# A change to a kernel

A Trainium2 kernel in raw Bass. Each change is traced through the code before it is run; then its result is given, and at the end why.

## The inputs

The reference program's inputs, by name, type and shape:

~~~text
L0_attn_x: float32 [32, 256, 128]
L0_attn_W_qkv: float32 [128, 384]
L0_attn_W_out: float32 [128, 128]
L0_ffn_router_w: float32 [8, 128]
L0_ffn_w1: float32 [128, 1536]
L0_ffn_w2: float32 [1536, 128]
~~~

## The kernel

This version passes the check below.

~~~python
from contextlib import ExitStack
import numpy as np
import concourse.bass as bass
from concourse import mybir
F32 = mybir.dt.float32
F32R = mybir.dt.float32r
ALU = mybir.AluOpType
ACT = mybir.ActivationFunctionType
AX = mybir.AxisListType
B, T, D = 32, 256, 128
P = 128
RT = T // P
BG = 2
TG = BG * RT
NTOK = TG * P
NG = B // BG
NT = B * RT
HEADS, HD = 16, 8
HALF = HD // 2
WIDTHS = [128] * 4 + [256] * 4
EXP = len(WIDTHS)
WTOT = sum(WIDTHS)
NC = WTOT // P
CQ = NC // TG
STAGE = NC // 2
PLACES = 2 * NC
DOWN_BEHIND = 9
EXPERT = [e for e, w_ in enumerate(WIDTHS) for _ in range(w_ // P)]
TOPK = 2
PAD = 96
PIECES = [(0, 2), (2, 4), (4, 6), (6, 8)]
PIECE_FROM = [sum(WIDTHS[:e0]) // P for e0, _ in PIECES]
PIECE_TO = [sum(WIDTHS[:e1]) // P for _, e1 in PIECES]
TINY = 1.2e-38
ROOT_CUT = 2e-19
KVW = D + HEADS
ROPE_BASE = 500000.0
EPS = 1e-5
SHIFT = 5
T_FIRST, T_LAST = -3, NG + SHIFT
class Step:
    def __init__(self, i, a, c, trips):
        self.i, self.a, self.c, self.trips = i, a, c, trips
    def __add__(self, k):
        return Step(self.i, self.a, self.c + k, self.trips)
    def __sub__(self, k):
        return self + (-k)
    def __mul__(self, k):
        return Step(self.i, self.a * k, self.c * k, self.trips)
    @property
    def last(self):
        return self.c + self.a * (self.trips - 1)
    @property
    def value(self):
        return self.i * self.a + self.c
def first(v):
    return v.c if isinstance(v, Step) else v
def last(v):
    return v.last if isinstance(v, Step) else v
def value(v):
    return v.value if isinstance(v, Step) else v
def due(v):
    assert (first(v) > 0) == (last(v) > 0)
    return first(v) > 0
def live(n):
    return first(n) >= 0 and last(n) < NG
def first_time(stream, n):
    return stream and not isinstance(n, Step) and n == 0
def done(n):
    if last(n) <= 0:
        return 0
    if first(n) >= NG:
        return NG
    assert first(n) >= 0 and last(n) <= NG
    return n
def pipeline(eng, iteration):
    for t in range(T_FIRST, T_LAST + 1):
        iteration(t, t % 2)
def constant_columns():
    inv = (1.0 / ROPE_BASE ** (np.arange(0, HD, 2, dtype=np.float32) / np.float32(HD))).astype(np.float32)
    ang = np.arange(T, dtype=np.float32)[:, None] * inv[None, :]
    cos, sin = np.cos(ang).astype(np.float32), np.sin(ang).astype(np.float32)
    col_f = np.arange(D) % HALF
    sign = np.where(np.arange(D) < D // 2, -1.0, 1.0).astype(np.float32)
    cos_k, sin_k = cos[:, col_f], sin[:, col_f] * sign
    swapped = (np.arange(D) + D // 2) % D
    scale = np.float32(HD ** -0.5)
    tok = (RT * np.arange(P)[None, :] + np.arange(RT)[:, None]).ravel()
    head_qk = (np.arange(D) % (D // 2)) // HALF
    head_v = np.arange(D) // HD
    parts = {
        "ident": np.eye(P),
        "expert": np.broadcast_to(np.arange(EXP)[None, :], (P, EXP)),
        "cos_q": cos_k[tok].T * scale,
        "sin_q": (sin_k[tok].T * scale)[swapped],
        "cos_k": cos_k.reshape(P, RT * D),
        "sin_k": sin_k.reshape(P, RT * D),
        "same_head": head_qk[:, None] == head_v[None, :],
        "in_head": head_qk[:, None] == np.arange(HEADS)[None, :],
    }
    where, at = {}, 0
    for name, v in parts.items():
        where[name] = (at, at + v.shape[1])
        at += v.shape[1]
    return np.concatenate([np.asarray(v, np.float32) for v in parts.values()], 1), where
CONST, WHERE = constant_columns()
def build(nc, x_in, wqkv, wout, router, w1, w2, const, out, rows):
    ctx = ExitStack()
    with ctx:
        def sb(name, shape, dt=F32):
            return ctx.enter_context(nc.sbuf_tensor(name, shape, dt))
        def sem(name):
            return ctx.enter_context(nc.semaphore(name))
        FFN = ("f1", "f2")
        STREAMS = ("f1", "at", "f2")
        x_sb = sb("x_sb", [P, NT, D])
        con = sb("con", [P, CONST.shape[1]])
        w1_hi = sb("w1_hi", [P, WTOT], F32R)
        w1_lo = sb("w1_lo", [P, WTOT], F32R)
        w2_hi = sb("w2_hi", [P, NC, D], F32R)
        w2_lo = sb("w2_lo", [P, NC, D], F32R)
        router_sb = sb("router_sb", [P, PAD])
        wq_hi, wq_lo = sb("wq_hi", [P, D], F32R), sb("wq_lo", [P, D], F32R)
        wkv_hi, wkv_lo = sb("wkv_hi", [P, 2 * D], F32R), sb("wkv_lo", [P, 2 * D], F32R)
        wout_sb = sb("wout_sb", [P, D])
        hid = sb("hid", [P, STAGE, NTOK])
        h_hi = sb("h_hi", [P, NC, NTOK], F32R)
        h_lo = sb("h_lo", [P, NC, NTOK], F32R)
        g_tok = {s: sb(f"g_tok_{s}", [P, EXP, TG]) for s in FFN}
        g_row = {s: sb(f"g_row_{s}", [EXP * TG, P]) for s in FFN}
        g_all = {s: sb(f"g_all_{s}", [P, EXP, NTOK]) for s in FFN}
        early = g_all["f2"][:].rearrange("p e t -> p (e t)")
        w1_raw, w2_raw = early[:, 0:WTOT], early[:, WTOT:2 * WTOT]
        wqkv_raw = early[:, 2 * WTOT:2 * WTOT + 3 * D]
        xn = {s: sb(f"xn_{s}", [P, TG, D]) for s in STREAMS}
        xT = sb("xT", [P, NTOK])
        xT = {s: xT for s in STREAMS}
        nx = {"f1": 2, "at": 1, "f2": 2}
        x_hi = {s: [sb(f"x_hi_{s}{u}", [P, NTOK], F32R) for u in range(nx[s])] for s in STREAMS}
        x_lo = {s: [sb(f"x_lo_{s}{u}", [P, NTOK], F32R) for u in range(nx[s])] for s in STREAMS}
        bn = {s: sb(f"bn_{s}", [P, TG, 6]) for s in STREAMS}
        mv = {s: sb(f"mv_{s}", [P, TG, 2]) for s in STREAMS}
        ve = {s: sb(f"ve_{s}", [P, TG]) for s in STREAMS}
        nm = {s: sb(f"nm_{s}", [P, TG]) for s in STREAMS}
        rstd = {s: sb(f"rstd_{s}", [P, TG]) for s in STREAMS}
        nbias = {s: sb(f"nbias_{s}", [P, TG]) for s in STREAMS}
        c_eps, c_mhalf, c_mone = sb("c_eps", [P, TG]), sb("c_mhalf", [P, TG]), sb("c_mone", [P, TG])
        ex = {s: sb(f"ex_{s}", [P, TG, EXP]) for s in FFN}
        prob = {s: sb(f"prob_{s}", [P, TG, EXP]) for s in FFN}
        odds = {s: sb(f"odds_{s}", [P, TG, EXP]) for s in FFN}
        best = {s: sb(f"best_{s}", [P, TG, 1 + EXP]) for s in FFN}
        which = {s: sb(f"which_{s}", [P, TG, EXP], mybir.dt.uint32) for s in FFN}
        chosen = {s: sb(f"chosen_{s}", [P, TG, TOPK, EXP]) for s in FFN}
        pick = {s: sb(f"pick_{s}", [P, TG, TOPK, EXP]) for s in FFN}
        tot = {s: sb(f"tot_{s}", [P, TG]) for s in FFN}
        rtot = {s: sb(f"rtot_{s}", [P, TG]) for s in FFN}
        cw = {s: sb(f"cw_{s}", [P, TG, TOPK]) for s in FFN}
        cwt = {s: sb(f"cwt_{s}", [P, TG, TOPK]) for s in FFN}
        root = {s: sb(f"root_{s}", [P, TG, TOPK]) for s in FFN}
        c_half, c_one, c_cut = sb("c_half", [P, TG, TOPK]), sb("c_one", [P, 1]), sb("c_cut", [P, 1])
        cw_sum = {s: sb(f"cw_sum_{s}", [P, 1]) for s in FFN}
        yT = sb("yT", [P, NTOK])
        qb, eq = sb("qb", [P, BG, T]), sb("eq", [P, BG, T])
        qf = sb("qf", [P, NTOK])
        ka, kb = sb("ka", [P, TG, D]), sb("kb", [P, TG, D])
        ek = kb
        kf = sb("kf", [P, TG, D])
        v_sb = sb("v_sb", [P, TG, D + 1])
        kvm = sb("kvm", [P, BG, KVW])
        den = sb("den", [P, TG, HEADS])
        rden = sb("rden", [P, TG, HEADS])
        attn = sb("attn", [P, TG, D])
        attnT = attn[:].rearrange("p k d -> p (k d)")
        def cc(name):
            a, b = WHERE[name]
            return con[:, a:b]
        ident = cc("ident")
        cos_q = cc("cos_q").unsqueeze(1).to_broadcast([P, BG, T])
        sin_q = cc("sin_q").unsqueeze(1).to_broadcast([P, BG, T])
        cos_k = cc("cos_k").rearrange("p (r d) -> p r d", r=RT)
        sin_k = cc("sin_k").rearrange("p (r d) -> p r d", r=RT)
        same_head = cc("same_head").unsqueeze(1).to_broadcast([P, BG, D])
        in_head = cc("in_head").unsqueeze(1).to_broadcast([P, BG, HEADS])
        expert = cc("expert").unsqueeze(1).unsqueeze(1).to_broadcast([P, TG, TOPK, EXP])
        bank = [ctx.enter_context(nc.psum_tensor(f"bank{i}", [P, 512], F32)) for i in range(8)]
        tp = bank[0]
        hp = bank[1:3]
        yp = {"f1": bank[3], "f2": bank[4]}
        a0, a1, a2 = bank[5:8]
        q_sum = a0[:].rearrange("p (b t) -> p b t", b=BG)
        s_load = [sem(f"s_load{u}") for u in range(2)]
        s_w1, s_w2, s_ident, s_con, s_wqkv, s_router, s_wout = (
            sem(n) for n in ("s_w1", "s_w2", "s_ident", "s_con", "s_wqkv", "s_router", "s_wout"))
        s_store = sem("s_store")
        s_gate = sem("s_gate")
        s_gate_sp = sem("s_gate_sp")
        s_w1hi, s_w1lo, s_w2hi, s_w2lo, s_wa_hi, s_wa_lo = (
            sem(n) for n in ("s_w1hi", "s_w1lo", "s_w2hi", "s_w2lo", "s_wa_hi", "s_wa_lo"))
        s_zero, s_pconst, s_set, s_floor = sem("s_zero"), sem("s_pconst"), sem("s_set"), sem("s_floor")
        def per(name, keys):
            return {s: sem(f"s_{name}_{s}") for s in keys}
        s_bn = per("bn", STREAMS)
        s_mv = per("mv", STREAMS)
        s_ve = per("ve", STREAMS)
        s_rstd = per("rstd", STREAMS)
        s_nb = per("nb", STREAMS)
        s_xn = per("xn", STREAMS)
        s_t = per("t", STREAMS)
        s_xT = per("xT", STREAMS)
        s_hi = per("hi", STREAMS)
        s_lo = per("lo", STREAMS)
        s_logit = per("logit", FFN)
        s_ex = per("ex", FFN)
        s_odds = per("odds", FFN)
        s_prob = per("prob", FFN)
        s_best = per("best", FFN)
        s_which = per("which", FFN)
        s_tot = per("tot", FFN)
        s_rtot = per("rtot", FFN)
        s_cw = per("cw", FFN)
        s_cwt = per("cwt", FFN)
        s_chosen = per("chosen", FFN)
        s_root = per("root", FFN)
        s_pick = per("pick", FFN)
        s_gt = per("gt", FFN)
        s_ct = per("ct", FFN)
        s_gr = per("gr", FFN)
        s_gd = per("gd", FFN)
        s_ga = {s: [sem(f"s_ga_{s}{h}") for h in range(len(PIECES))] for s in FFN}
        s_p1 = per("p1", FFN)
        s_z = per("z", FFN)
        s_sq = per("sq", FFN)
        s_hhi = per("hhi", FFN)
        s_hlo = per("hlo", FFN)
        s_p2 = per("p2", FFN)
        s_yT = per("yT", FFN)
        s_y = per("y", FFN)
        s_x = per("x", FFN)
        names = "q qa qb xq eq qf kv ka kb v xk ek kf state kvm kvs nd den rden attn at atT y x2".split()
        A = {n: sem(f"s_a_{n}") for n in names}
        other = {"f1": "f2", "f2": "f1"}
        off = {"f1": 0, "f2": SHIFT}
        def turns(s, t):
            return done(t + 1 + (1 if s == "f2" else 0) - off[other[s]])
        def alone(s, t):
            return not live(t + 1 - SHIFT) if s == "f1" else not live(t + 2)
        def lonely(s, n):
            return n < SHIFT if s == "f1" else n >= NG - 1 - SHIFT
        def aside(s, n):
            return lonely(s, n) and ((SHIFT - n) % 2 == 1 if s == "f1" else (NG - SHIFT - n) % 2 == 0)
        def y_bank(s, n):
            return yp[other[s] if aside(s, n) else s]
        def chunks(t, place, behind=0):
            out = []
            for s, start in (("f1", 0), ("f2", NC)):
                for back in range(2):
                    k = place + PLACES * back - start - behind
                    step = 2 if alone(s, t - back) else 1
                    n = t - back + 1 - off[s]
                    if live(n) and k % step == 0 and 0 <= k // step < NC:
                        out.append((s, n, k // step, back))
            return out
        x_dram = x_in.rearrange("b (p r) d -> p b (r d)", r=RT)
        o_dram = out.rearrange("b (p r) d -> p b (r d)", r=RT)
        x_rows = x_sb[:].rearrange("p (b r) d -> p b (r d)", r=RT)
        block = ctx.enter_context(nc.Block())
        @block.sync
        def _(sp):
            def load(n, u):
                g, before = value(n), value((n - u) * 8)
                if due((n - u) * 8):
                    sp.wait_ge(s_load[u], before)
                    sp.sem_inc(s_gate_sp, 1)
                sp.dma_start(x_rows[:, bass.ds(g * BG, BG), :], x_dram[:, bass.ds(g * BG, BG), :]) \
                    .then_inc(s_load[u], 16)
            def load_pairs(n, trips):
                with sp.Fori(0, trips) as i:
                    for u in range(2):
                        load(Step(i, 2, n + u, trips), u)
            def broadcast(s, n):
                if not live(n):
                    return
                made, read, written = value(n + 1), value(n * 16), value(n * 16 + 16)
                used = [value(n * NC - (NC - c)) for c in PIECE_TO]
                sp.wait_ge(s_gr[s], made)
                sp.sem_inc(s_gate_sp, 1)
                if due(n):
                    for arrived in s_ga[s]:
                        sp.wait_ge(arrived, read)
                        sp.sem_inc(s_gate_sp, 1)
                sp.dma_start(rows[s].rearrange("e (k p) -> (e k) p", k=TG), g_row[s][:]).then_inc(s_gd[s], 16)
                sp.wait_ge(s_gd[s], written)
                sp.sem_inc(s_gate_sp, 1)
                if s == "f2" and not due(n):
                    sp.wait_ge(s_w1lo, 1)
                    sp.wait_ge(s_w2lo, 1)
                    sp.wait_ge(s_wa_lo, 1)
                for k, (e0, e1) in enumerate(PIECES):
                    if due(n):
                        sp.wait_ge(s_z[s], used[k])
                        sp.sem_inc(s_gate_sp, 1)
                    flat = rows[s][e0:e1].rearrange("e t -> (e t)").unsqueeze(0)
                    sp.dma_start(g_all[s][:, e0:e1, :].rearrange("p e t -> p (e t)"),
                                 flat.to_broadcast([P, (e1 - e0) * NTOK])).then_inc(s_ga[s][k], 16)
            def store(n):
                if not live(n):
                    return
                g, final = value(n), value(n + 1)
                sp.wait_ge(s_x["f2"], final)
                sp.sem_inc(s_gate_sp, 1)
                sp.dma_start(o_dram[:, bass.ds(g * BG, BG), :], x_rows[:, bass.ds(g * BG, BG), :]) \
                    .then_inc(s_store, 16)
            def iteration(t, par):
                broadcast("f2", t + 1 - SHIFT)
                broadcast("f1", t + 2)
                if first_time(True, t + 2):
                    load_pairs(4, 3)
                if first_time(True, t + 1):
                    load_pairs(10, NG // 2 - 5)
                if alone("f2", t - 2):
                    store(t - 1 - SHIFT)
                if not alone("f2", t - 1):
                    store(t - SHIFT)
            first_part = WHERE["expert"][1]
            load(0, 0)
            sp.dma_start(w1_raw, w1).then_inc(s_w1, 16)
            load(1, 1)
            sp.dma_start(con[:, first_part:], const[:, first_part:]).then_inc(s_con, 16)
            sp.dma_start(w2_raw.rearrange("p (c d) -> p c d", c=NC), w2.rearrange("(c p) d -> p c d", p=P)) \
                .then_inc(s_w2, 16)
            load(2, 0)
            sp.dma_start(wqkv_raw, wqkv).then_inc(s_wqkv, 16)
            sp.dma_start(wout_sb[:], wout).then_inc(s_wout, 16)
            load(3, 1)
            pipeline(sp, iteration)
            sp.wait_ge(s_store, NG * 16)
        @block.tensor
        def _(pe):
            mm = nc.tensor.matmul
            def tp_free(t, pos):
                n = [done(m + (pos > k)) for k, m in
                     enumerate((t + 2, t + 1 - SHIFT, t - 1, t + 2 - SHIFT, t + 2))]
                if due(n[0]):
                    pe.wait_ge(s_ex["f1"], value(n[0]))
                if due(n[1]):
                    pe.wait_ge(s_gr["f2"], value(n[1]))
                if due(n[2]):
                    pe.wait_ge(s_xT["at"], value(n[2]))
                if due(n[3]):
                    pe.wait_ge(s_ex["f2"], value(n[3]))
                if due(n[4]):
                    pe.wait_ge(s_gr["f1"], value(n[4]))
            def transpose(s, n, t, pos):
                if not live(n):
                    return
                pe.wait_ge(s_xn[s], value(n + 1))
                tp_free(t, pos)
                for k in range(TG):
                    i = nc.tensor.transpose(tp[:, k * P:(k + 1) * P], xn[s][:, k, :], ident)
                i.then_inc(s_t[s], 1)
            def weight_rows(s, n, t, pos):
                if not live(n):
                    return
                pe.wait_ge(s_gt[s], value(n + 1))
                tp_free(t, pos)
                nc.tensor.transpose(tp[0:EXP * TG, 0:P], g_tok[s][:].rearrange("p e k -> p (e k)"), ident) \
                    .then_inc(s_ct[s], 1)
            def logits(s, n):
                if not live(n):
                    return
                pe.wait_ge(s_xT[s], value(n + 1))
                if first_time(s == "f1", n):
                    pe.wait_ge(s_router, 16)
                for k in range(TG):
                    i = mm(tp[:, k * P:k * P + PAD], xT[s][:, k * P:(k + 1) * P], router_sb[:], start=True, stop=True)
                i.then_inc(s_logit[s], 1)
            def up(s, n, c, t, par):
                u = (par + 1 + off[s]) % 2
                if c == 0:
                    pe.wait_ge(s_lo[s], value(n + 1))
                    if first_time(s == "f1", n):
                        pe.wait_ge(s_w1lo, 1)
                if c < 2:
                    m = turns(s, t) * NC
                    if due(m):
                        pe.wait_ge(s_z[other[s]], value(m))
                m = n * NC + max(c - 1, 0)
                if due(m):
                    pe.wait_ge(s_z[s], value(m))
                w = slice(c * P, (c + 1) * P)
                o = hp[c % 2][:]
                mm(o, w1_hi[:, w], x_hi[s][u][:], start=True, stop=False)
                mm(o, w1_hi[:, w], x_lo[s][u][:], start=False, stop=False)
                mm(o, w1_lo[:, w], x_hi[s][u][:], start=False, stop=True).then_inc(s_p1[s], 1)
            def down(s, n, c):
                pe.wait_ge(s_hlo[s], value(n * NC + c + 1))
                if c == 0:
                    two_banks = n <= SHIFT if s == "f1" else n > NG - SHIFT
                    if two_banks and n >= 2:
                        pe.wait_ge(s_x[s], n - 1)
                    elif s == "f2" and aside(s, n):
                        pe.wait_ge(s_x["f1"], NG)
                    elif not two_banks and n >= 1:
                        pe.wait_ge(s_x[s], n)
                    if s == "f2" and n == 0:
                        pe.wait_ge(s_x["f1"], SHIFT)
                    if first_time(s == "f1", n):
                        pe.wait_ge(s_w2lo, 1)
                o = y_bank(s, n)[:]
                mm(o, w2_hi[:, c, :], h_hi[:, c, :], start=(c == 0), stop=False)
                mm(o, w2_hi[:, c, :], h_lo[:, c, :], start=False, stop=False)
                i = mm(o, w2_lo[:, c, :], h_hi[:, c, :], start=False, stop=(c == NC - 1))
                if c % CQ == CQ - 1:
                    i.then_inc(s_p2[s], 1)
            def back(s, n):
                if not live(n):
                    return
                pe.wait_ge(s_yT[s], value(n + 1))
                o = y_bank(s, n)
                for k in range(TG):
                    i = nc.tensor.transpose(o[:, k * D:(k + 1) * D], yT[:, k * P:(k + 1) * P], ident)
                i.then_inc(s_y[s], 1)
            def quarter(t, j, par):
                for place in range(CQ * j, CQ * (j + 1)):
                    for s, n, c, ago in chunks(t, place):
                        up(s, n, c, t - ago, (par + ago) % 2)
                    for s, n, c, ago in chunks(t, place, DOWN_BEHIND):
                        down(s, n, c)
            def split_product(o, parts):
                for k, (a, b) in enumerate(parts):
                    i = mm(o, a, b, start=(k == 0), stop=(k == len(parts) - 1))
                return i
            def q(n):
                if not live(n):
                    return
                pe.wait_ge(s_lo["at"], value(n + 1))
                if first_time(True, n):
                    pe.wait_ge(s_wa_lo, 1)
                if due(n):
                    pe.wait_ge(A["attn"], value(n))
                hi, lo = x_hi["at"][0][:], x_lo["at"][0][:]
                split_product(a0[:], [(wq_hi[:], hi), (wq_hi[:], lo), (wq_lo[:], hi)]).then_inc(A["q"], 1)
            def kv(n, b):
                if not live(n):
                    return
                if b == 0:
                    if due(n):
                        pe.wait_ge(A["x2"], value(n))
                else:
                    if due(n):
                        pe.wait_ge(A["atT"], value(n))
                for r in range(RT):
                    c = slice((b * RT + r) * P, (b * RT + r + 1) * P)
                    hi, lo = x_hi["at"][0][:, c], x_lo["at"][0][:, c]
                    i = split_product((a2, a1)[b][:, r * 2 * D:(r + 1) * 2 * D],
                                      [(hi, wkv_hi[:]), (lo, wkv_hi[:]), (hi, wkv_lo[:])])
                i.then_inc(A["kv"], 1)
            def state(n):
                if not live(n):
                    return
                pe.wait_ge(A["kf"], value(n + 1))
                pe.wait_ge(A["qf"], value(n + 1))
                if first_time(True, n):
                    pe.wait_ge(s_set, 1)
                pe.wait_ge(A["v"], value(n * BG + BG))
                for b in range(BG):
                    for r in range(RT):
                        k = b * RT + r
                        i = mm(a1[:, b * 2 * D:b * 2 * D + D + 1], kf[:, k, :], v_sb[:, k, :],
                               start=(r == 0), stop=(r == RT - 1))
                i.then_inc(A["state"], 1)
            def attend(n):
                if not live(n):
                    return
                pe.wait_ge(A["kvs"], value(n + 1))
                for b in range(BG):
                    for r in range(RT):
                        k = b * RT + r
                        i = mm((a2, a0)[b][:, r * 2 * D:r * 2 * D + KVW], qf[:, k * P:(k + 1) * P],
                               kvm[:, b, :], start=True, stop=True)
                i.then_inc(A["nd"], 1)
            def attn_transpose(n):
                if not live(n):
                    return
                pe.wait_ge(A["attn"], value(n + 1))
                for k in range(TG):
                    i = nc.tensor.transpose(a1[:, k * P:(k + 1) * P], attn[:, k, :], ident)
                i.then_inc(A["at"], 1)
            def out_proj(n):
                if not live(n):
                    return
                pe.wait_ge(A["atT"], value(n + 1))
                if first_time(True, n):
                    pe.wait_ge(s_wout, 16)
                for k in range(TG):
                    i = mm(a2[:, k * D:(k + 1) * D], attnT[:, k * P:(k + 1) * P], wout_sb[:], start=True, stop=True)
                i.then_inc(A["y"], 1)
            pe.wait_ge(s_ident, 16)
            def iteration(t, par):
                transpose("f1", t + 2, t, 0)
                quarter(t, 0, par)
                state(t - 2)
                logits("f1", t + 2)
                quarter(t, 1, par)
                weight_rows("f2", t + 1 - SHIFT, t, 1)
                attend(t - 2)
                quarter(t, 2, par)
                transpose("at", t - 1, t, 2)
                quarter(t, 3, par)
                attn_transpose(t - 2)
                if alone("f1", t - 1):
                    back("f1", t)
                if not alone("f2", t - 1):
                    back("f2", t - SHIFT)
                transpose("f2", t + 2 - SHIFT, t, 3)
                quarter(t, 4, par)
                out_proj(t - 2)
                q(t - 1)
                logits("f2", t + 2 - SHIFT)
                quarter(t, 5, par)
                weight_rows("f1", t + 2, t, 4)
                quarter(t, 6, par)
                kv(t - 1, 0)
                kv(t - 1, 1)
                quarter(t, 7, par)
                if alone("f2", t - 1):
                    back("f2", t - SHIFT)
                if not alone("f1", t):
                    back("f1", t + 1)
            pipeline(pe, iteration)
        @block.scalar
        def _(act):
            fn = nc.scalar.activation
            first_part = WHERE["expert"][1]
            act.dma_start(con[:, 0:first_part], const[:, 0:first_part]).then_inc(s_ident, 16)
            act.wait_ge(s_zero, 1)
            act.dma_start(router_sb[:, 0:EXP], router).then_inc(s_router, 16)
            def norm(s, n):
                if not live(n):
                    return
                act.wait_ge(s_nb[s], value(n + 1))
                if due(n):
                    act.wait_ge(s_t[s], value(n))
                for k in range(TG):
                    tile = x_sb[:, bass.ds(value(n * TG + k), 1), :].rearrange("p a d -> p (a d)")
                    i = fn(xn[s][:, k, :], tile, ACT.Identity, bias=nbias[s][:, k:k + 1], scale=rstd[s][:, k:k + 1])
                i.then_inc(s_xn[s], 1)
            def evacuate_x(s, n, t, pos):
                if not live(n):
                    return
                act.wait_ge(s_t[s], value(n + 1))
                for q, m in (("f1", t + 2), ("at", t - 1), ("f2", t + 2 - SHIFT)):
                    m = done(m + 1 if STREAMS.index(q) < pos else m)
                    if due(m):
                        act.wait_ge(s_lo[q], value(m))
                fn(xT[s][:], tp[:], ACT.Copy).then_inc(s_xT[s], 1)
            def exp_logits(s, n):
                if not live(n):
                    return
                act.wait_ge(s_logit[s], value(n + 1))
                if due(n):
                    act.wait_ge(s_odds[s], value(n))
                l = tp[:].rearrange("p (k e) -> p k e", k=TG)[:, :, 0:EXP]
                fn(ex[s][:], l, ACT.Exp, scale=-1.0).then_inc(s_ex[s], 1)
                if due(n):
                    act.wait_ge(s_prob[s], value(n))
                act.wait_ge(s_ex[s], value(n + 1))
                fn(odds[s][:], ex[s][:], ACT.Identity, bias=c_one[:, 0:1]).then_inc(s_odds[s], 1)
            def rows_of_weights(s, n):
                if not live(n):
                    return
                act.wait_ge(s_ct[s], value(n + 1))
                if due(n):
                    act.wait_ge(s_gd[s], value(n * 16))
                fn(g_row[s][:], tp[0:EXP * TG, 0:P], ACT.Relu, bias=c_cut[0:EXP * TG, 0:1]).then_inc(s_gr[s], 1)
            def squares(t, j):
                todo = [k for place in range(CQ * j, CQ * (j + 1)) for k in chunks(t, place)]
                for k in range(len(todo) + 1):
                    if k < len(todo):
                        s, n, c, ago = todo[k]
                        h = hid[:, c % STAGE, :]
                        act.wait_ge(s_z[s], value(n * NC + c + 1))
                        fn(h, h, ACT.Square).then_inc(s_sq[s], 1)
                    if k > 0:
                        s, n, c, ago = todo[k - 1]
                        if c % CQ == 0 or k == 1:
                            m = turns(s, t - ago) * TG + (c // CQ + 1 - TG)
                            if due(m):
                                act.wait_ge(s_p2[other[s]], value(m))
                            m = n * TG + (c // CQ + 1 - TG)
                            if due(m):
                                act.wait_ge(s_p2[s], value(m))
                        act.wait_ge(s_sq[s], value(n * NC + c + 1))
                        fn(h_hi[:, c, :], hid[:, c % STAGE, :], ACT.Copy).then_inc(s_hhi[s], 1)
            def copy_yT(s, n, t):
                if not live(n):
                    return
                act.wait_ge(s_p2[s], value(n * TG + TG))
                if due(n):
                    act.wait_ge(s_y[s], value(n))
                m = done(t - SHIFT + 1) if s == "f1" else done(t + 1)
                if due(m):
                    act.wait_ge(s_y[other[s]], value(m))
                fn(yT[:], y_bank(s, n)[:], ACT.Copy, scale=0.5).then_inc(s_yT[s], 1)
            def exp_q(n):
                if live(n):
                    act.wait_ge(A["xq"], value(n + 1))
                    fn(eq[:], q_sum, ACT.Exp, bias=minus_one[:, 0:1]).then_inc(A["eq"], 1)
            def exp_k(n):
                if live(n):
                    act.wait_ge(A["xk"], value(n + 1))
                    fn(ek[:], ka[:], ACT.Exp, bias=minus_one[:, 0:1]).then_inc(A["ek"], 1)
            def copy_v(n):
                if not live(n):
                    return
                for b in range(BG):
                    act.wait_ge(A["kb"], value(n * BG + b + 1))
                    if b == 0:
                        if due(n):
                            act.wait_ge(A["state"], value(n))
                    src = (a2, a1)[b][:].rearrange("p (r c) -> p r c", r=RT)[:, :, D:2 * D]
                    fn(v_sb[:, b * RT:(b + 1) * RT, 0:D], src, ACT.Copy).then_inc(A["v"], 1)
            def copy_attnT(n):
                if live(n):
                    act.wait_ge(A["at"], value(n + 1))
                    fn(attnT, a1[:], ACT.Copy).then_inc(A["atT"], 1)
            act.wait_ge(s_pconst, 1)
            def iteration(t, par):
                n1, n2, n2_last = t + 1, t + 1 - SHIFT, t - SHIFT
                evacuate_x("f1", t + 2, t, 0)
                squares(t - 1, 7)
                norm("at", t - 1)
                exp_logits("f1", t + 2)
                squares(t, 0)
                norm("f2", t + 2 - SHIFT)
                squares(t, 1)
                rows_of_weights("f2", n2)
                if not live(t - SHIFT):
                    norm("f1", t + 3)
                if alone("f1", t - 1):
                    copy_yT("f1", t, t - 1)
                evacuate_x("at", t - 1, t, 1)
                if not alone("f2", t - 1):
                    copy_yT("f2", n2_last, t)
                squares(t, 2)
                squares(t, 3)
                copy_attnT(t - 2)
                evacuate_x("f2", t + 2 - SHIFT, t, 2)
                if live(t - SHIFT):
                    norm("f1", t + 3)
                exp_logits("f2", t + 2 - SHIFT)
                squares(t, 4)
                squares(t, 5)
                rows_of_weights("f1", t + 2)
                if first_time(True, t + 3):
                    act.wait_ge(s_w1, 16)
                    fn(w1_hi[:], w1_raw, ACT.Copy).then_inc(s_w1hi, 1)
                if first_time(True, t + 2):
                    act.wait_ge(s_w2, 16)
                    fn(w2_hi[:], w2_raw.rearrange("p (c d) -> p c d", c=NC), ACT.Copy).then_inc(s_w2hi, 1)
                if not alone("f1", t):
                    copy_yT("f1", n1, t)
                if alone("f2", t - 1):
                    copy_yT("f2", n2_last, t)
                squares(t, 6)
                exp_q(t - 1)
                copy_v(t - 1)
                exp_k(t - 1)
            minus_one = c_mone
            pipeline(act, iteration)
        @block.gpsimd
        def _(pool):
            gp = nc.gpsimd
            gp.memset(router_sb[:], 0.0).then_inc(s_zero, 1)
            gp.memset(c_eps[:], EPS)
            gp.memset(c_mhalf[:], -0.5)
            gp.memset(c_half[:], 0.5)
            gp.memset(c_one[:], 1.0)
            gp.memset(c_cut[:], -ROOT_CUT)
            gp.memset(c_mone[:], -1.0).then_inc(s_pconst, 1)
            pool.wait_ge(s_pconst, 1)
            def inv_std(s, n):
                if not live(n):
                    return
                pool.wait_ge(s_mv[s], value(n + 1))
                gp.tensor_tensor(ve[s][:], mv[s][:, :, 1], c_eps[:], ALU.add).then_inc(s_ve[s], 1)
                gp.tensor_tensor(nm[s][:], mv[s][:, :, 0], c_mone[:], ALU.mult).then_inc(s_ve[s], 1)
                pool.wait_ge(s_ve[s], value(n * 2 + 2))
                gp.tensor_tensor(rstd[s][:], ve[s][:], c_mhalf[:], ALU.pow).then_inc(s_rstd[s], 1)
                pool.wait_ge(s_rstd[s], value(n + 1))
                gp.tensor_tensor(nbias[s][:], nm[s][:], rstd[s][:], ALU.mult).then_inc(s_nb[s], 1)
            def low_part(s, n, par):
                if not live(n):
                    return
                u = par if nx[s] == 2 else 0
                pool.wait_ge(s_hi[s], value(n + 1))
                gp.tensor_tensor(x_lo[s][u][:], xT[s][:], x_hi[s][u][:].bitcast(F32), ALU.subtract).then_inc(s_lo[s], 1)
            def root_of_weights(s, n):
                if not live(n):
                    return
                pool.wait_ge(s_cwt[s], value(n + 1))
                gp.tensor_tensor(root[s][:], cwt[s][:], c_half[:], ALU.pow).then_inc(s_root[s], 1)
            def remainders(t, *places):
                for place in places:
                    for s, n, c, _ in chunks(t, place):
                        pool.wait_ge(s_hhi[s], value(n * NC + c + 1))
                        gp.tensor_tensor(h_lo[:, c, :], hid[:, c % STAGE, :], h_hi[:, c, :].bitcast(F32),
                                         ALU.subtract).then_inc(s_hlo[s], 1)
            def iteration(t, par):
                remainders(t - 1, 21, 22)
                low_part("f1", t + 2, par)
                remainders(t - 1, 23)
                remainders(t, 0, 1)
                inv_std("f1", t + 3)
                remainders(t, 2, 3, 4, 5, 6)
                root_of_weights("f1", t + 2)
                remainders(t, 7)
                low_part("at", t - 1, 0)
                remainders(t, 8, 9, 10)
                low_part("f2", t + 2 - SHIFT, (par + SHIFT) % 2)
                remainders(t, 11)
                remainders(t, 12, 13, 14, 15)
                inv_std("at", t)
                remainders(t, 16, 17, 18)
                root_of_weights("f2", t + 2 - SHIFT)
                remainders(t, 19)
                inv_std("f2", t + 3 - SHIFT)
                remainders(t, 20)
                if first_time(True, t + 2):
                    pool.wait_ge(s_w2hi, 1)
                    gp.tensor_tensor(w2_lo[:], w2_raw.rearrange("p (c d) -> p c d", c=NC),
                                     w2_hi[:].bitcast(F32), ALU.subtract).then_inc(s_w2lo, 1)
            pipeline(pool, iteration)
        @block.vector
        def _(dve):
            v = nc.vector
            v.memset(v_sb[:, :, D:D + 1], 1.0).then_inc(s_set, 1)
            v.memset(best["f1"][:, :, 0:1], 1e-20)
            v.memset(best["f2"][:, :, 0:1], 1e-20).then_inc(s_floor, 1)
            dve.wait_ge(s_floor, 1)
            def split_w1():
                dve.wait_ge(s_w1hi, 1)
                v.tensor_tensor(w1_lo[:], w1_raw, w1_hi[:].bitcast(F32), ALU.subtract).then_inc(s_w1lo, 1)
            def split_attention_weights():
                dve.wait_ge(s_wqkv, 16)
                wq, wkv = wqkv_raw[:, 0:D], wqkv_raw[:, D:3 * D]
                v.tensor_copy(wq_hi[:], wq)
                v.tensor_copy(wkv_hi[:], wkv).then_inc(s_wa_hi, 1)
                dve.wait_ge(s_wa_hi, 1)
                v.tensor_tensor(wq_lo[:], wq, wq_hi[:].bitcast(F32), ALU.subtract)
                v.tensor_tensor(wkv_lo[:], wkv, wkv_hi[:].bitcast(F32), ALU.subtract).then_inc(s_wa_lo, 1)
            def stats(s, n, par):
                if not live(n):
                    return
                if s == "f1":
                    dve.wait_ge(s_load[par], value(n * 8 + (16 - 8 * par)))
                elif s == "at":
                    dve.wait_ge(s_x["f1"], value(n + 1))
                else:
                    dve.wait_ge(A["x2"], value(n + 1))
                if due(n):
                    dve.wait_ge(s_nb[s], value(n))
                dve.sem_inc(s_gate, 1)
                for k in range(TG):
                    tile = x_sb[:, bass.ds(value(n * TG + k), 1), :].rearrange("p a d -> p (a d)")
                    i = v.bn_stats(bn[s][:, k, :], tile)
                i.then_inc(s_bn[s], 1)
            def mean_variance(s, n):
                if not live(n):
                    return
                dve.wait_ge(s_bn[s], value(n + 1))
                dve.sem_inc(s_gate, 1)
                for k in range(TG):
                    i = v.bn_aggr(mv[s][:, k, :], bn[s][:, k, :])
                i.then_inc(s_mv[s], 1)
            def high_part(s, n, par):
                if not live(n):
                    return
                u = par if nx[s] == 2 else 0
                dve.wait_ge(s_xT[s], value(n + 1))
                v.tensor_copy(x_hi[s][u][:], xT[s][:]).then_inc(s_hi[s], 1)
            def take_sigmoid(s, n):
                if live(n):
                    dve.wait_ge(s_odds[s], value(n + 1))
                    v.reciprocal(prob[s][:], odds[s][:]).then_inc(s_prob[s], 1)
            def best_two(s, n):
                if not live(n):
                    return
                dve.wait_ge(s_prob[s], value(n + 1))
                dve.sem_inc(s_gate, 1)
                for k in range(TG):
                    i = v.max(best[s][:, k, 1:], prob[s][:, k, :])
                i.then_inc(s_best[s], 1)
            def where_two(s, n):
                if not live(n):
                    return
                dve.wait_ge(s_best[s], value(n + 1))
                dve.sem_inc(s_gate, 1)
                v.tensor_reduce(tot[s][:], best[s][:, :, 0:1 + TOPK], AX.X, ALU.add).then_inc(s_tot[s], 1)
                for k in range(TG):
                    i = v.max_index(which[s][:, k, :], best[s][:, k, 1:], prob[s][:, k, :])
                i.then_inc(s_which[s], 1)
                dve.wait_ge(s_tot[s], value(n + 1))
                v.reciprocal(rtot[s][:], tot[s][:]).then_inc(s_rtot[s], 1)
            def weigh_two(s, n, step):
                if not live(n):
                    return
                if step == 0:
                    dve.wait_ge(s_rtot[s], value(n + 1))
                    v.tensor_tensor(cw[s][:], best[s][:, :, 1:1 + TOPK], rtot[s][:].unsqueeze(2).to_broadcast([P, TG, TOPK]),
                                    ALU.mult).then_inc(s_cw[s], 1)
                elif step == 1:
                    dve.wait_ge(s_cw[s], value(n + 1))
                    v.tensor_scalar(cwt[s][:], cw[s][:], TINY, 0.0, ALU.max, ALU.add, accum_out=cw_sum[s][:]) \
                        .then_inc(s_cwt[s], 1)
            def choose_two(s, n):
                if not live(n):
                    return
                dve.wait_ge(s_which[s], value(n + 1))
                v.tensor_tensor(chosen[s][:], which[s][:, :, 0:TOPK].unsqueeze(3).to_broadcast([P, TG, TOPK, EXP]),
                                expert, ALU.is_equal).then_inc(s_chosen[s], 1)
            def spread_roots(s, n, step):
                if not live(n):
                    return
                if step == 0:
                    dve.wait_ge(s_root[s], value(n + 1))
                    dve.wait_ge(s_chosen[s], value(n + 1))
                    v.tensor_tensor(pick[s][:], chosen[s][:], root[s][:].unsqueeze(3).to_broadcast([P, TG, TOPK, EXP]),
                                    ALU.mult).then_inc(s_pick[s], 1)
                elif step == 1:
                    dve.wait_ge(s_pick[s], value(n + 1))
                    if due(n):
                        dve.wait_ge(s_ct[s], value(n))
                    v.tensor_reduce(g_tok[s][:].rearrange("p e k -> p k e"), pick[s][:].rearrange("p k i e -> p k e i"),
                                    AX.X, ALU.add).then_inc(s_gt[s], 1)
            def weighted(t, place):
                for s, n, c, ago in chunks(t, place):
                    if c in PIECE_FROM:
                        dve.wait_ge(s_ga[s][PIECE_FROM.index(c)], value(n * 16 + 16))
                    m = n * NC + (c - STAGE + 1)
                    if due(m):
                        dve.wait_ge(s_hlo[s], value(m))
                    m = turns(s, t - ago) * NC + (c - STAGE + 1)
                    if c < STAGE and due(m):
                        dve.wait_ge(s_hlo[other[s]], value(m))
                    dve.wait_ge(s_p1[s], value(n * NC + c + 1))
                    v.scalar_tensor_tensor(hid[:, c % STAGE, :], hp[c % 2][:], 0.0, g_all[s][:, EXPERT[c], :],
                                           ALU.max, ALU.mult).then_inc(s_z[s], 1)
            def add_moe(s, n):
                if live(n):
                    y = y_bank(s, n)
                    dve.wait_ge(s_y[s], value(n + 1))
                    tiles = x_sb[:, bass.ds(value(n * TG), TG), :]
                    v.tensor_tensor(tiles, y[:].rearrange("p (k d) -> p k d", k=TG), tiles, ALU.add) \
                        .then_inc(s_x[s], 1)
            def rope_q_sin(n):
                if live(n):
                    if first_time(True, n):
                        dve.wait_ge(s_con, 16)
                    dve.wait_ge(A["q"], value(n + 1))
                    for here, there in ((0, P // 2), (P // 2, 0)):
                        i = v.tensor_tensor(qb[here:here + P // 2], q_sum[there:there + P // 2],
                                            sin_q[there:there + P // 2], ALU.mult)
                    i.then_inc(A["qb"], 1)
            def rope_q_cos(n):
                if live(n):
                    v.tensor_tensor(q_sum, q_sum, cos_q, ALU.mult).then_inc(A["qa"], 1)
            def rope_q_sum(n):
                if not live(n):
                    return
                dve.wait_ge(A["qa"], value(n + 1))
                dve.wait_ge(A["qb"], value(n + 1))
                v.scalar_tensor_tensor(q_sum, q_sum, 1.0, qb[:], ALU.add, ALU.add).then_inc(A["xq"], 1)
            def q_features(n):
                if live(n):
                    dve.wait_ge(A["eq"], value(n + 1))
                    if due(n):
                        dve.wait_ge(A["nd"], value(n))
                    v.scalar_tensor_tensor(qf[:].rearrange("p (b t) -> p b t", b=BG), eq[:], 1.0, q_sum, ALU.min, ALU.max) \
                        .then_inc(A["qf"], 1)
            def rope_k(n, b):
                if not live(n):
                    return
                dve.wait_ge(A["kv"], value(n * BG + b + 1))
                if b == 0:
                    if due(n):
                        dve.wait_ge(A["kf"], value(n))
                k = (a2, a1)[b][:].rearrange("p (r c) -> p r c", r=RT)[:, :, 0:D]
                tiles = slice(b * RT, (b + 1) * RT)
                v.tensor_tensor(ka[:, tiles, :], k, cos_k, ALU.mult).then_inc(A["ka"], 1)
                swapped = k.rearrange("p r (w c) -> p r w c", w=2)[:, :, ::-1, :]
                v.tensor_tensor(kb[:, tiles, :].rearrange("p r (w c) -> p r w c", w=2), swapped,
                                sin_k.rearrange("p r (w c) -> p r w c", w=2), ALU.mult).then_inc(A["kb"], 1)
            def rope_k_sum(n):
                if live(n):
                    dve.wait_ge(A["kb"], value(n * BG + BG))
                    v.scalar_tensor_tensor(ka[:], ka[:], 1.0, kb[:], ALU.add, ALU.add).then_inc(A["xk"], 1)
            def k_features(n):
                if live(n):
                    dve.wait_ge(A["ek"], value(n + 1))
                    v.scalar_tensor_tensor(kf[:], ek[:], 1.0, ka[:], ALU.min, ALU.max).then_inc(A["kf"], 1)
            def mask_state(n):
                if not live(n):
                    return
                dve.wait_ge(A["state"], value(n + 1))
                st = a1[:].rearrange("p (b c) -> p b c", b=BG)
                v.tensor_tensor(kvm[:, :, 0:D], st[:, :, 0:D], same_head, ALU.mult).then_inc(A["kvm"], 1)
                v.tensor_tensor(kvm[:, :, D:KVW], st[:, :, D:D + 1].to_broadcast([P, BG, HEADS]), in_head, ALU.mult) \
                    .then_inc(A["kvs"], 1)
            def normalise(n, step):
                if not live(n):
                    return
                if step == 0:
                    dve.wait_ge(A["nd"], value(n + 1))
                    for b in range(BG):
                        nd = (a2, a0)[b][:].rearrange("p (r c) -> p r c", r=RT)
                        i = v.tensor_scalar(den[:, b * RT:(b + 1) * RT, :], nd[:, :, D:KVW], 1e-6, None, ALU.max)
                    i.then_inc(A["den"], 1)
                elif step == 1:
                    dve.wait_ge(A["den"], value(n + 1))
                    v.reciprocal(rden[:], den[:]).then_inc(A["rden"], 1)
                elif step == 2:
                    dve.wait_ge(A["rden"], value(n + 1))
                    for b in range(BG):
                        nd = (a2, a0)[b][:].rearrange("p (r c) -> p r c", r=RT)
                        i = v.tensor_tensor(attn[:, b * RT:(b + 1) * RT, :].rearrange("p r (h c) -> p r h c", h=HEADS),
                                            nd[:, :, 0:D].rearrange("p r (h c) -> p r h c", h=HEADS),
                                            rden[:, b * RT:(b + 1) * RT, :].unsqueeze(3)
                                            .to_broadcast([P, RT, HEADS, HD]), ALU.mult)
                    i.then_inc(A["attn"], 1)
            def add_attention(n):
                if live(n):
                    dve.wait_ge(A["y"], value(n + 1))
                    tiles = x_sb[:, bass.ds(value(n * TG), TG), :]
                    v.tensor_tensor(tiles, a2[:].rearrange("p (k d) -> p k d", k=TG), tiles, ALU.add).then_inc(A["x2"], 1)
            def iteration(t, par):
                p2 = (par + SHIFT) % 2
                n1, n2, n2_last = t + 2, t + 2 - SHIFT, t + 1 - SHIFT
                if first_time(True, t + 1):
                    split_attention_weights()
                if alone("f2", t - 2):
                    add_moe("f2", t - 1 - SHIFT)
                k_features(t - 2)
                q_features(t - 2)
                weighted(t, 0)
                high_part("f1", n1, par)
                spread_roots("f2", n2_last, 0)
                weighted(t, 1)
                spread_roots("f2", n2_last, 1)
                weighted(t, 2)
                if not alone("f1", t - 1):
                    add_moe("f1", t)
                weighted(t, 3)
                stats("f1", t + 3, (par + 1) % 2)
                weighted(t, 4)
                take_sigmoid("f1", n1)
                mean_variance("f1", t + 3)
                if first_time(True, t + 3):
                    split_w1()
                mask_state(t - 2)
                weighted(t, 5)
                best_two("f1", n1)
                weighted(t, 6)
                where_two("f1", n1)
                weighted(t, 7)
                normalise(t - 2, 0)
                weigh_two("f1", n1, 0)
                weighted(t, 8)
                normalise(t - 2, 1)
                weigh_two("f1", n1, 1)
                weighted(t, 9)
                normalise(t - 2, 2)
                weighted(t, 10)
                high_part("at", t - 1, 0)
                choose_two("f1", n1)
                weighted(t, 11)
                weighted(t, 12)
                high_part("f2", n2, p2)
                spread_roots("f1", n1, 0)
                weighted(t, 13)
                spread_roots("f1", n1, 1)
                weighted(t, 14)
                if alone("f1", t - 1):
                    add_moe("f1", t)
                if not alone("f2", t - 1):
                    add_moe("f2", t - SHIFT)
                weighted(t, 15)
                rope_q_sin(t - 1)
                weighted(t, 16)
                take_sigmoid("f2", n2)
                stats("at", t, 0)
                weighted(t, 17)
                mean_variance("at", t)
                best_two("f2", n2)
                weighted(t, 18)
                add_attention(t - 2)
                where_two("f2", n2)
                weighted(t, 19)
                rope_q_cos(t - 1)
                weigh_two("f2", n2, 0)
                weighted(t, 20)
                rope_q_sum(t - 1)
                stats("f2", t + 3 - SHIFT, 0)
                weigh_two("f2", n2, 1)
                weighted(t, 21)
                mean_variance("f2", t + 3 - SHIFT)
                choose_two("f2", n2)
                rope_k(t - 1, 0)
                weighted(t, 22)
                rope_k(t - 1, 1)
                weighted(t, 23)
                rope_k_sum(t - 1)
            pipeline(dve, iteration)
_INS = ["x", "wqkv", "wout", "router", "w1", "w2", "const"]
def kernel(L0_attn_x, L0_attn_W_qkv, L0_attn_W_out, L0_ffn_router_w, L0_ffn_w1, L0_ffn_w2):
    import concourse.bacc as bacc
    from concourse.bass_utils import run_bass_kernel_spmd
    w = np.asarray(L0_attn_W_qkv).reshape(D, 3, HEADS, 2, HALF)
    qk = w[:, 0:2].transpose(0, 1, 3, 2, 4).reshape(D, 2 * D)
    arrays = {
        "x": np.ascontiguousarray(L0_attn_x),
        "wqkv": np.ascontiguousarray(np.concatenate([qk, w[:, 2].reshape(D, D)], 1)),
        "wout": np.ascontiguousarray(L0_attn_W_out),
        "router": np.ascontiguousarray(np.asarray(L0_ffn_router_w).T),
        "w1": np.ascontiguousarray(L0_ffn_w1),
        "w2": np.ascontiguousarray(L0_ffn_w2),
        "const": CONST,
    }
    nc = bacc.Bacc("TRN2", target_bir_lowering=False, num_devices=1,
                   dynamic_dma_scratch_size=1024)
    aps = [nc.dram_tensor(f"in_{n}", arrays[n].shape, F32, kind="ExternalInput").ap() for n in _INS]
    out = nc.dram_tensor("out_x", (B, T, D), F32, kind="ExternalOutput").ap()
    rows = {s: nc.dram_tensor(f"rows_{s}", (EXP, NTOK), F32).ap() for s in ("f1", "f2")}
    build(nc, *aps, out, rows)
    r = run_bass_kernel_spmd(nc, [{f"in_{n}": arrays[n] for n in _INS}], core_ids=[0])
    return r.results[0]["out_x"]
~~~

## The check

Each version is built for the chip and then run in the instruction-level simulator with its race detector on. The run must end, and the outputs must be finite and agree with the reference within bounds. A version can fail by a data race, a semaphore race, a deadlock, NaN or inf, wrong values, a read of memory that it has not written, or a refusal by the build. The simulator fills memory that was never written with NaN and refuses most reads of bytes that still belong to an earlier tile. The race detector takes semaphore waits and drains, with what follows from them, as order. Queue order serves between TensorE's matmuls and transposes, except in the row-tile case below; on another engine it does not order a compute instruction's write after an earlier compute instruction's read, whatever the distance. It also counts as data races, when nothing orders them, two engines on one PSUM bank and 32-partition quadrant, reads included; two matmuls from different row tiles of one tiling mode into one bank and quadrant; and two Pool instructions in which different Q7 cores both read or both write the same 16 partitions, the cores being counted from each operand's start partition. A wait on an engine's compute instruction covers its earlier compute instructions. Most reads of SBUF or PSUM bytes last written under another tensor's name are refused, padding included.

## Change 1, to the kernel above

~~~diff
--- before.py
+++ after.py
@@ -346,6 +346,7 @@
                     pe.wait_ge(s_gr["f2"], value(n[1]))
                 if due(n[2]):
                     pe.wait_ge(s_xT["at"], value(n[2]))
+                    pe.wait_ge(s_hi["at"], value(n[2]))
                 if due(n[3]):
                     pe.wait_ge(s_ex["f2"], value(n[3]))
                 if due(n[4]):
@@ -369,6 +370,7 @@
                 if not live(n):
                     return
                 pe.wait_ge(s_xT[s], value(n + 1))
+                pe.wait_ge(s_hi[s], value(n + 1))
                 if first_time(s == "f1", n):
                     pe.wait_ge(s_router, 16)
                 for k in range(TG):
@@ -693,6 +695,7 @@
                 if not live(n):
                     return
                 u = par if nx[s] == 2 else 0
+                pool.wait_ge(s_xT[s], value(n + 1))
                 pool.wait_ge(s_hi[s], value(n + 1))
                 gp.tensor_tensor(x_lo[s][u][:], xT[s][:], x_hi[s][u][:].bitcast(F32), ALU.subtract).then_inc(s_lo[s], 1)
             def root_of_weights(s, n):
@@ -777,8 +780,8 @@
                 if not live(n):
                     return
                 u = par if nx[s] == 2 else 0
-                dve.wait_ge(s_xT[s], value(n + 1))
-                v.tensor_copy(x_hi[s][u][:], xT[s][:]).then_inc(s_hi[s], 1)
+                dve.wait_ge(s_t[s], value(n + 1))
+                v.tensor_copy(x_hi[s][u][:], tp[:]).then_inc(s_hi[s], 1)
             def take_sigmoid(s, n):
                 if live(n):
                     dve.wait_ge(s_odds[s], value(n + 1))
~~~

### Trace

1. The diff, hunk by hunk.
- Hunk 1: `tp_free` on TensorE also waits on `s_hi["at"]` for `n[2]`. It touches `tp` = `bank[0]`.
- Hunk 2: `logits` also waits on `s_hi[s] >= n + 1` before its matmuls into `tp`.
- Hunk 3: `low_part` on Pool also waits on `s_xT[s] >= n + 1`. It touches `xT`, `x_hi` and `x_lo`.
- Hunk 4: `high_part` on VectorE waits on `s_t[s]` in place of `s_xT[s]`, and copies `x_hi[s][u]` from `tp[:]` (PSUM) in place of `xT[s][:]` (SBUF).

2. Is the new operand in hunk 4 legal? `tp` is `[128, 512]` float32 and `x_hi` is `[P, NTOK]` float32r, with NTOK = 4 × 128 = 512, so the shapes agree. The instruction has one tensor input from PSUM, which VectorE may read, and its output is in SBUF. The build has nothing here to refuse.

3. Who writes the bytes before the first read? `transpose` writes `tp[:, k * P:(k + 1) * P]` for k = 0..3, which is columns 0-511 on all 128 partitions, and ends with `i.then_inc(s_t[s], 1)`. The Trainium skill, page "PSUM — Partial Sum Buffer", states that matmuls start and complete in program order, so the increment on the last transpose covers the four. `dve.wait_ge(s_t[s], value(n + 1))` orders the copy after them, under the name `bank0`.

4. Who else reads `tp` after that increment? ScalarE's `evacuate_x` begins with `act.wait_ge(s_t[s], value(n + 1))` and ends with `fn(xT[s][:], tp[:], ACT.Copy).then_inc(s_xT[s], 1)`. Both engines now start from the same semaphore value and read all of bank 0, in all four quadrants. The old line `dve.wait_ge(s_xT[s], value(n + 1))` held VectorE behind this ScalarE copy, and it is removed.

5. Does another wait order the two reads on the first trip, t = -2, s = "f1", n = 0?
- ScalarE: `evacuate_x("f1", 0, -2, 0)` waits `s_t["f1"] >= 1`. With pos = 0 the `s_lo` counts are `done(0)`, `done(-3)` and `done(-5)`, all 0, so there is no further wait. Its earlier waits, at t = -3, are `s_pconst`, `s_nb["f1"] >= 1` and `s_w1`. They reach VectorE only as far as `mean_variance("f1", 0)`, which precedes `high_part`.
- VectorE: at t = -2, `k_features(-4)` and `q_features(-4)` are not live. `weighted(-2, 0)` finds n = -1 or -2 for f1 and n = -6 or -7 for f2, so it emits nothing. `high_part("f1", 0, 0)` then waits only `s_t["f1"] >= 1`.
- What `s_t["f1"] >= 1` carries: TensorE waited `s_xn["f1"] >= 1`, which is ScalarE's `norm` at t = -3, earlier than the evacuation.
- VectorE's own last wait on ScalarE was `s_w1hi >= 1` in `split_w1` at t = -3, also earlier than the evacuation.

No chain runs in either direction between the ScalarE read and the VectorE read.

6. Are two reads a fault? The check counts two engines on one PSUM bank and quadrant as a data race, reads included. The PSUM page of the Trainium skill agrees: a ScalarE read beside a VectorE read in one bank and quadrant raised `PSUM_COLLISION` on every measured execute, with wrong data for the readers. The pair in step 5 is such a case, at the first use of the changed copy.

7. Later trips, briefly. At t = 1, `high_part("at", 0, 0)` follows `weighted(1, 10)`, whose waits are on `s_p1`, `s_hlo` and `s_ga`. An order through `s_hlo` and `s_hhi` may arise in some middle trips, but it cannot repair t = -2. The last uses, f1 at t = 13 and f2 at t = 18, carry the same pair of `s_t` waits.

8. Hunks 1 and 2: can TensorE overwrite `tp` under the VectorE read? For f1 and f2 the next writer is `logits`, now held by `s_hi[s] >= n + 1`. For "at" the next writer passes `tp_free`. At t = 1, pos 3, `n[2] = done(0 + 1) = 1`, so it waits `s_hi["at"] >= 1`. That side is closed by the two added lines.

9. Do the new TensorE waits form a cycle? `logits("f1", t + 2)` sits after `quarter(t, 0, par)`. `high_part("f1")` follows `weighted(t, 0)`, which needs only `up` at place 0 of quarter 0. `transpose("f2")` sits after quarter 3 (places 9-11), and `high_part("at")` follows `weighted(t, 10)`. `logits("f2")` sits after quarter 4 (places 12-14), and `high_part("f2")` follows `weighted(t, 12)`. Each producer depends on TensorE work issued before the wait, so these places show no cycle.

10. Hunk 3. `x_lo = xT - x_hi` reads `xT`, and `s_hi` no longer implies that `xT` is written. The added `pool.wait_ge(s_xT[s], value(n + 1))` restores that order. `s_xT[s]` has one incrementing instruction per group, so the value is unambiguous. The values of `x_hi` are the same float32 data as before.

11. Weighing. The build should accept the kernel, and the overwrite of `tp`, the read of `xT` and the cycles are closed. The unordered ScalarE and VectorE reads of bank 0 at t = -2 remain on every schedule, since no semaphore joins them. The run is expected to stop there with a data race, a PSUM bank conflict, before any value is compared.

Verdict before the run: it fails with a data race (chance of passing: 3 in 100).

### Result

The version failed with a data race.

~~~text
PsumBankConflict: PSUM bank conflict (core 0): DVE READ(bank0) and the earlier Activation READ(bank0) both use PSUM bank 0, partitions 0-31, and nothing orders them: the earlier instruction is Activation instruction #8 and engine DVE is only synchronized with Activation instructions through #7.
Prior Instruction I-5921 : ACT Activation wait:S[s_t_f1]>=1 out=[dt.float32@xT_set:[[512, 128], [1, 512]]] in=[dt.float32@bank0_set:[[512, 128], [1, 512]], 0, 1, 0] func=ActivationFunctionType.Copy  update:S[s_xT_f1]++1
Current Instruction I-10172 : DVE TensorCopy wait:S[s_t_f1]>=1 out=[dt.float32r@x_hi_f10_set:[[512, 128], [1, 512]]] in=[dt.float32@bank0_set:[[512, 128], [1, 512]]]  update:S[s_hi_f1]++1
~~~

## Trying a fix

Steps 4 to 6 found this fault. Current I-10172 is the `high_part` copy, prior I-5921 the `evacuate_x` copy, Activation #8; DVE is synchronized only through #7. Both wait `s_t_f1 >= 1`. Waiting on `s_xT[s]` again orders them while the source stays `tp`.

~~~diff
--- before.py
+++ after.py
@@ -781,5 +781,5 @@
                     return
                 u = par if nx[s] == 2 else 0
-                dve.wait_ge(s_t[s], value(n + 1))
+                dve.wait_ge(s_xT[s], value(n + 1))
                 v.tensor_copy(x_hi[s][u][:], tp[:]).then_inc(s_hi[s], 1)
             def take_sigmoid(s, n):
~~~

`s_xT[s]` fires when the ScalarE copy completes, and that copy itself waited on `s_t[s]`, so the PSUM copy follows both for all three streams. The added `s_hi` waits still hold later writers of `tp`. The remaining risk is a cycle through those TensorE waits; `high_part` needs only places 0, 10 and 12, whose `up` calls come before them, so passing is likely. Chance of passing: 93 in 100.

The patched version passed the check.

The run confirms the restored order and the absence of a cycle in the simulator; the patched version was not run on a chip. The patch cures the fault. It gives up the overlap of the two `tp` reads; the PSUM source stays. No hunk was tested alone. The forecast's "needs only places 0, 10 and 12" is false: `weighted` also waits on `s_ga` and `s_hlo`.

## Why change 1 failed

The deciding rule is the check's: two engines on one PSUM bank and quadrant race unless something orders them, reads included. Before the change `high_part` read `xT[s][:]` in SBUF after `s_xT`, so the ScalarE copy was the sole reader of `tp` at that point.

A run on a chip would be harmed when the two reads overlap. This kernel on a chip: not run.

The trace in hindsight. The forecast of the trace was right. Steps 4 to 6 decided it. Four details are false, and none changes the verdict. Step 8 puts the guard at t = 1, pos 3, but `transpose("f2", -2, 1, 3)` is not live there and returns before `tp_free`; the next writer of `tp` is `weight_rows("f1", 3, 1, 4)`, whose `tp_free` at pos 4 makes the same wait on `s_hi["at"] >= 1`. Step 5 places the wait on `s_pconst` at t = -3, but it stands before the pipeline, as does the wait on `s_zero` that the step leaves out; both come from Pool memsets and order nothing between the two reads. Step 9 says that `weighted(t, 0)` needs only `up` at place 0, but it also waits on `s_ga` and, once due, on `s_hlo`. Step 7 lists `s_ga` among the waits of `weighted(1, 10)`, but that call handles only chunk 5 of f1's group 2, which is not in `PIECE_FROM`, so it waits only on `s_hlo` and `s_p1`.

The trace named no second fault, and the run of the patched version shows none. Step 2's reading that the operand is legal is settled by the build accepting it. The patched version keeps the copy from `tp` and the added TensorE waits, so its run supports the conclusions of steps 8 and 9 in the simulator. Step 7's doubt about order in middle trips stays open for the failing version, since its run stopped at the first group.

To carry over. When a read moves from an SBUF copy to the PSUM tile behind it, list every other engine that reads or writes that bank and quadrant, and check that semaphore waits or drains, or what follows from them, order these accesses against the new read. A shared wait on the producer does not order two readers.
